# A change to a kernel

A Trainium2 kernel in raw Bass. Each change is traced through the code before it is run; then its result is given, and at the end why.

## The inputs

The reference program's inputs, by name, type and shape:

~~~text
x: float32 [128, 64, 128]
ctx_1024: float32 [128, 64, 128]
itok_BxS_0_4095: int32 [128, 64]
itok_BxS_0_511: int32 [128, 64]
L0_xattn_Wq: float32 [128, 128]
L0_xattn_bq: float32 [128]
L0_xattn_Wk: float32 [128, 128]
L0_xattn_bk: float32 [128]
L0_xattn_Wv: float32 [128, 128]
L0_xattn_bv: float32 [128]
L0_xattn_Wo: float32 [128, 128]
L0_xattn_bo: float32 [128]
L0_ffn_w1: float32 [512, 128]
L0_ffn_b1: float32 [512]
L0_ffn_w2: float32 [128, 512]
L0_ffn_b2: float32 [128]
L1_xattn_Wq: float32 [128, 128]
L1_xattn_bq: float32 [128]
L1_xattn_Wk: float32 [128, 128]
L1_xattn_bk: float32 [128]
L1_xattn_Wv: float32 [128, 128]
L1_xattn_bv: float32 [128]
L1_xattn_Wo: float32 [128, 128]
L1_xattn_bo: float32 [128]
L1_ffn_sim_matrix: float32 [128, 16]
L1_ffn_gates: float32 [16]
L1_ffn_q_proj: float32 [16, 128, 128]
L1_ffn_k_proj: float32 [16, 128, 128]
L1_ffn_v_proj: float32 [16, 128, 128]
L1_ffn_o_proj: float32 [16, 128, 128]
L2_xattn_Wq: float32 [128, 128]
L2_xattn_Wkv: float32 [16, 128]
L2_xattn_Wc: float32 [128, 128]
L2_ffn_attn_nw: float32 [128]
L2_ffn_attn_nb: float32 [128]
L2_ffn_wg: float32 [128, 8]
L2_ffn_inter_w: float32 [8, 128, 512]
L2_ffn_inter_b: float32 [8, 512]
L2_ffn_output_w: float32 [8, 512, 128]
L2_ffn_output_b: float32 [8, 128]
L2_ffn_res_inter_w: float32 [128, 512]
L2_ffn_res_inter_b: float32 [512]
L2_ffn_res_output_w: float32 [512, 128]
L2_ffn_res_output_b: float32 [128]
L2_ffn_res_coef: float32 [128, 2]
L3_xattn_kv_pos_ids: int32 [64]
L3_xattn_Wq: float32 [128, 128]
L3_xattn_Wkv: float32 [128, 256]
L3_xattn_Wo: float32 [128, 128]
L3_ffn_W_in: float32 [128, 512]
L3_ffn_b_in: float32 [512]
L3_ffn_W_out: float32 [512, 128]
L3_ffn_b_out: float32 [128]
~~~

## The kernel

This version passes the check below. Parts that the changes do not touch are left out, as marked.

~~~python
from contextlib import ExitStack
from collections import namedtuple
import concourse.bass as bass
import numpy as np
from concourse import mybir
ALU = mybir.AluOpType
ACT = mybir.ActivationFunctionType
AX_X = mybir.AxisListType.X
F32 = mybir.dt.float32
BF16 = mybir.dt.bfloat16
I32 = mybir.dt.int32
P = 128
D = 128
S = 64
H = 16
HD = D // H
TG = 4
GT = TG * P
# ... lines 19 to 32 left out
class Chain:
    def __init__(self, eng, sem, i=None, per=0):
        self.eng, self.sem, self.i, self.per, self.n = eng, sem, i, per, 0
    def did(self, ins):
        ins.then_inc(self.sem, 1)
        self.n += 1
        return self.n
    def wait(self, n=None):
        n = self.n if n is None else n
        self.eng.wait_ge(self.sem, n if self.i is None else self.per * self.i + n)
    def close(self):
        assert self.i is None or self.per == self.n, f"a round has {self.n} steps, not {self.per}"
def wait(eng, sem, value):
    if not isinstance(value, int) or value > 0:
        eng.wait_ge(sem, value)
def settle(eng, k):
    eng.sem_inc(k.settled, 1)
def pipeline(eng, count, parts, unroll=2, behind=2):
# ... lines 51 to 89 left out
        last = dve.tensor_scalar(h[:, j, :], k.x[:, t, :], k.mv[:, t, 0:1], k.rstd[:, bass.ds(t, 1)],
                                 ALU.subtract, ALU.mult)
# ... lines 92 to 103 left out
        last = dve.bn_aggr(k.mvn[:, u, j, :], k.bn6[:, u, j, :])
# ... lines 105 to 123 left out
    chain = Chain(dve, s.stats_chain, g, tiles)
# ... lines 125 to 129 left out
        last = dve.bn_aggr(k.mvn[:, par, j, :], k.bn6[:, par, j, :])
# ... lines 131 to 149 left out
        last = pe.transpose(out[:, P * j:P * j + P], src[:, j, :], k.ident[:, :])
# ... lines 151 to 187 left out
def phase_l0_attention(nc, k):
    d = k.dram
    with ExitStack() as ctx:
        def sb(name, shape, dt=F32):
            return ctx.enter_context(nc.sbuf_tensor(f"l0a_{name}", shape, dt))
# ... lines 193 to 205 left out
        hT = sb("hT", [P, GT])
        e = sb("e", [P, 2, GT])
        r = sb("r", [P, 2, GT])
        qk = sb("qk", [P, 2, TG, D])
# ... lines 210 to 215 left out
        turn_bank, k_bank, v_bank, q_bank = k.psum[0:4]
# ... lines 217 to 291 left out
        def _(act):
# ... lines 293 to 295 left out
            def norm(g, m):
                wait(act, s.hT_psum, g)
                settle(act, k)
                for j in range(TG):
                    t = TG * g + j
                    last = act.activation(h[:, j, :], k.x[:, bass.ds(t, 1), :], ACT.Identity, bias=shift[:, bass.ds(t, 1)],
                                          scale=k.rstd[:, bass.ds(t, 1)])
# ... lines 303 to 398 left out
def phase_l0_ffn(nc, k):
    d = k.dram
    FC = F0 // P
    RING4 = 4
    with ExitStack() as ctx:
        def sb(name, shape, dt=F32):
            return ctx.enter_context(nc.sbuf_tensor(f"l0f_{name}", shape, dt))
# ... lines 406 to 487 left out
        def _(act):
# ... lines 489 to 492 left out
            def copy_qT(g, m):
# ... lines 494 to 496 left out
                act.copy(qT[:, m % 2, :], psb[4][:, 0:GT]).then_inc(s.qT_ready, 1)
            def gelu(g, m):
                wait(act, s.q2_ready, g - 3)
                for j in range(TG):
                    act.wait_ge(s.h_psum, TG * g + j + 1)
                    act.activation(h2[:, m, j, :], ps[j], ACT.Gelu, scale=sx[:, m, STEP, j:j + 1]).then_inc(s.gelu_ready, 1)
# ... lines 503 to 510 left out
            def scale(g, m):
# ... lines 512 to 523 left out
        def _(pool):
# ... lines 525 to 530 left out
            def add_bias(g, m):
# ... lines 532 to 534 left out
                pool.tensor_tensor(x, x, b2[:, :].unsqueeze(1).to_broadcast([P, TG, D]), ALU.add).then_inc(s.biased, 1)
# ... lines 536 to 547 left out
        def _(dve):
# ... lines 549 to 554 left out
            for n, (w, wq, count) in enumerate(((w1f[:, :], w1[:, :], F0 * D), (w2f[:, :], w2[:, :, :].rearrange("p c n -> p (c n)"), F0 * D))):
# ... lines 556 to 561 left out
                chain.wait(chain.did(dve.tensor_scalar(w, w, ROUND, 1.0, ALU.subtract, ALU.min)))
                dve.tensor_scalar(wq, w, -1.0, None, ALU.max).then_inc(s.w_ready, 1)
# ... lines 564 to 573 left out
            def quantise_x(g, m):
# ... lines 575 to 590 left out
                dve.tensor_scalar(q[:, m % 2], hq[:, :, :], ROUND, ROUND, ALU.add, ALU.subtract).then_inc(s.q_ready, 1)
# ... lines 592 to 602 left out
            def quantise_h(g, m):
                dve.wait_ge(s.scaled, g + 1)
                wait(dve, s.q2T_psum, g - 1)
                dve.tensor_scalar(q2[:, m % 2], h2[:, m], ROUND, ROUND, ALU.add, ALU.subtract).then_inc(s.q2_ready, 1)
# ... lines 607 to 627 left out
def attention_core(nc, k, name, r, softmax_scale, wo_name, mask=None, bo=None):
    assert k.NT % TG == 0
    with ExitStack() as ctx:
        def sb(n, shape, dt=F32):
            return ctx.enter_context(nc.sbuf_tensor(f"{name}_{n}", shape, dt))
# ... lines 633 to 655 left out
        def _(pool):
# ... lines 657 to 660 left out
            def prepare(t, j):
# ... lines 662 to 666 left out
                pool.tensor_tensor(kbd[:, par],
                                   r.kT[:, bass.ds(P * t, P)].rearrange("p (b n) -> p b n", b=2).unsqueeze(2).to_broadcast([P, 2, 4, S]),
                                   k.headmask.unsqueeze(1).unsqueeze(3).to_broadcast([P, 2, 4, S]), ALU.mult).then_inc(s.q_ready, 1)
            def add_bias(t, j):
                if bo and j == TG - 1:
                    settle(pool, k)
                    x = k.x[:, bass.ds(t - TG + 1, TG), :]
                    pool.tensor_tensor(x, x, orow[:, :].unsqueeze(1).to_broadcast([P, TG, D]), ALU.add).then_inc(s.biased, TG)
# ... lines 675 to 732 left out
        def _(act):
            def copy_pT(t, j):
                act.wait_ge(s.pT_psum, t + 1)
                wait(act, s.o_psum, t - 1)
                act.copy(pT[:, j % 2].rearrange("p a n -> p (a n)"), k.banks[:, 4:6, :].rearrange("p a n -> p (a n)")).then_inc(s.pT_ready, 1)
            def exp(t, j):
                act.wait_ge(s.centred, t + 1)
                all_heads = prob[:, j % 2].rearrange("p a n -> p (a n)")
                act.activation(all_heads, all_heads, ACT.Exp, scale=softmax_scale).then_inc(s.exp_ready, 1)
            act.activation(never[:, :], k.ident, ACT.Copy, scale=NEG).then_inc(s.never_ready, 1)
            act.wait_ge(s.cleared, 1)
            def copy_q(t, j):
                wait(act, s.score_psum, t - 1)
                settle(act, k)
                act.copy(qT[:, j % 2], r.qT[:, bass.ds(P * t, P)]).then_inc(s.qT_ready, 1)
# ... lines 748 to 759 left out
        def _(dve):
            dve.wait_ge(s.weights, 16 * 2)
            def centre(t, j):
# ... lines 763 to 767 left out
                dve.tensor_tensor(prob[:, par].rearrange("p (a b) n -> p a b n", a=4), scores,
                                  top[:, :].rearrange("p (a b) -> p a b", a=4).unsqueeze(3).to_broadcast([P, 4, 4, S]),
                                  ALU.subtract).then_inc(s.centred, 1)
# ... lines 771 to 807 left out
class AttentionCore:
    def __init__(self, nc, k, ctx, s, name, softmax_scale, bias=None, v_pairs=H // 2):
        def sb(n, shape, dt=F32):
            return ctx.enter_context(nc.sbuf_tensor(f"{name}_{n}", shape, dt))
        self.k, self.s, self.scale, self.bias, self.v_pairs = k, s, softmax_scale, bias, v_pairs
# ... lines 813 to 878 left out
    def exp(self, act, t, r):
# ... lines 880 to 882 left out
        act.activation(all_heads, all_heads, ACT.Exp, scale=self.scale).then_inc(s.exp_ready, 1)
# ... lines 884 to 889 left out
    def centre(self, dve, t, r):
# ... lines 891 to 895 left out
        dve.tensor_tensor(self.prob[:, r % 2], self.scores, self.top[:, :].unsqueeze(2).to_broadcast([P, H, S]),
                          ALU.subtract).then_inc(s.centred, 1)
# ... lines 898 to 921 left out
        chain = Chain(dve, s.stats_chain, tile, 1)
# ... lines 923 to 932 left out
    def add_bias(self, pool, t, r):
        k, s = self.k, self.s
        if self.bias is not None and r % TG == TG - 1:
# ... lines 936 to 938 left out
            pool.tensor_tensor(x, x, self.bias.unsqueeze(1).to_broadcast([P, TG, D]), ALU.add).then_inc(s.biased, TG)
# ... lines 940 to 948 left out
def phase_l1_attention(nc, k):
    with ExitStack() as ctx:
        def sb(name, shape, dt=F32):
            return ctx.enter_context(nc.sbuf_tensor(f"l1a_{name}", shape, dt))
        s = sems(nc, ctx, "l1a", CORE_SEMS + "var_ready std_ready rstd_ready bk_ready cleared ctx_loaded hT_psum hT_ready q_psum k_psum v_psum row_psum row_ready")
        orow = sb("orow", [P, D])
        core = AttentionCore(nc, k, ctx, s, "l1a", float(HD) ** -0.5, orow[:, :])
# ... lines 956 to 961 left out
        hT = sb("hT", [P, GT])
# ... lines 963 to 966 left out
        def _(sp):
            for n, name in enumerate("qkv"):
                sp.dma_start(w[:, n, :], k.dram[f"L1_xattn_W{name}T"]).then_inc(s.weights, 16)
            for n, name in enumerate("qk"):
# ... lines 971 to 985 left out
        def _(pe):
            pe.wait_ge(s.weights, WEIGHTS)
            pe.matmul(hq_bank[:, 0:D], bv[:, 0:1].to_broadcast([P, P]), core.wo[:, :], start=True, stop=True).then_inc(s.row_psum, 1)
            pe.wait_ge(s.row_ready, 1)
            pe.wait_ge(s.cleared, 1)
            def feed(t, r):
# ... lines 992 to 1001 left out
                elif j == 2:
                    pe.wait_ge(s.hT_ready, at + TG)
                    pe.matmul(hq_bank, w[:, 0, :], hT[:, :], start=True, stop=True).then_inc(s.q_psum, TG)
# ... lines 1005 to 1011 left out
            pipeline(pe, k.NT, [(4, lambda t, r: core.score(pe, t, r, k.causalb[:, 0:S])), (5, lambda t, r: core.turn(pe, t, r)),
                                (7, lambda t, r: core.project(pe, t, r)), (6, lambda t, r: core.weigh(pe, t, r)), (0, feed)],
                     unroll=RING, behind=8)
        @block.scalar
        def _(act):
            finish_stats_act(act, k, s)
            act.wait_ge(s.bk_ready, 1)
            def spread_k(t, r, slots):
# ... lines 1020 to 1023 left out
                for n in slots:
                    last = act.activation(core.kbd[:, u, n, :], k_bank, ACT.Identity, bias=bk[:, n:n + 1], scale=k.headmask8[:, n:n + 1])
                return last
            def feed(t, r):
# ... lines 1028 to 1031 left out
                elif j == 1:
                    act.wait_ge(s.hT_psum, at + TG)
                    wait(act, s.q_psum, at)
                    act.copy(hT[:, :], hq_bank).then_inc(s.hT_ready, TG)
# ... lines 1036 to 1040 left out
                else:
                    act.wait_ge(s.v_psum, at + TG)
                    wait(act, s.o_psum, at - TG)
                    for p in range(2):
                        half = slice(64 * p, 64 * p + 64)
                        last = act.copy(core.v_slots(u, p), hq_bank[half, :].rearrange("k (m e n) -> k m e n", e=2, n=HD))
                    last.then_inc(s.v_ready, TG)
            pipeline(act, k.NT, [(5, lambda t, r: core.copy_pT(act, t, r)), (4, lambda t, r: core.exp(act, t, r)), (0, feed)],
                     unroll=RING, behind=8)
        @block.vector
        def _(dve):
# ... lines 1052 to 1056 left out
            def feed(t, r):
                j, u = r % TG, r // TG
                at = t - j
                if j == 0:
                    wait(dve, s.hT_psum, at)
                    for n in range(TG):
                        last = dve.tensor_scalar(h[:, n, :], k.x[:, bass.ds(t + n, 1), :], k.mv[:, bass.ds(t + n, 1), 0],
                                                 k.rstd[:, bass.ds(t + n, 1)], ALU.subtract, ALU.mult)
                    last.then_inc(s.x_read, TG)
            pipeline(dve, k.NT, [(4, lambda t, r: core.centre(dve, t, r)), (6, lambda t, r: core.normalise(dve, t, r)),
                                 (7, lambda t, r: core.new_x(dve, t, r)), (0, feed)], unroll=RING, behind=8)
def first_max(dve, chain, z, count, w):
    shape = [P, z.shape[1], z.shape[2]]
    chain.wait(chain.did(dve.tensor_reduce(w.top, z, AX_X, ALU.max)))
    chain.wait(chain.did(dve.tensor_tensor(w.hot, z, w.top.unsqueeze(2).to_broadcast(shape), ALU.is_equal)))
    chain.wait(chain.did(dve.tensor_tensor(w.hot, w.hot, count.unsqueeze(1).to_broadcast(shape), ALU.mult)))
    chain.wait(chain.did(dve.tensor_reduce(w.index, w.hot, AX_X, ALU.min)))
    chain.wait(chain.did(dve.tensor_tensor(w.hot, count.unsqueeze(1).to_broadcast(shape),
                                           w.index.unsqueeze(2).to_broadcast(shape), ALU.is_equal)))
def weave(eng, count, deepest, step, unroll=2, behind=2):
    start = deepest + behind
    start += (count - start) % unroll
    def run(n, turn):
        step(n, lambda lag: (turn - lag) % unroll, lambda lag: not isinstance(n, int) or 0 <= n - lag < count)
# ... lines 1081 to 1088 left out
def phase_l1_ffn(nc, k):
    E = 16
    CHUNKS = 8
    EC = E // CHUNKS
    PAIRS = E // 2
    HT = GT // 2
    RING_S = 2
    NB = 8
    with ExitStack() as ctx:
        def sb(name, shape, dt=F32):
# ... lines 1099 to 1110 stand in the diff
        rnorm = sb("rnorm", [P, k.NT])
        lift = sb("lift", [P, k.NT])
        h = sb("h", [P, TG, D])
        hT = sb("hT", [P, 2, GT + HT])
        z = sb("z", [P, TG, E])
        gw = sb("gw", [P, 5, TG, E])
        g1 = sb("g1", [P, 6, TG])
        rw = sb("rw", [P, TG, 32])
# ... lines 1119 to 1127 stand in the diff
        aoT = sb("aoT", [P, 2, GT])
# ... lines 1129 to 1141 stand in the diff
            sp.dma_start(sim[:, 0, :], k.dram["L1_ffn_sim_matrix"]).then_inc(s.gate_weights, 16)
# ... lines 1143 to 1149 stand in the diff
                sp.dma_start(flat(w[:, n]), k.dram[f"L1_ffn_{name}_proj"]).then_inc(s.weights, 16)
            def spread(g, m):
# ... lines 1152 to 1157 stand in the diff
                for c in range(CHUNKS):
                    wait(sp, s.ae_ready, E * (g - 2) + EC * (c + 1))
                    sp.dma_start(rwb[:, m, EC * c:EC * c + EC, :],
                                 shares[bass.ds(g * E + EC * c, EC), :].unsqueeze(0).to_broadcast([P, EC, GT]))\
                        .then_inc(rwb_loaded[c], 16)
# ... lines 1163 to 1167 left out
        def _(pe):
            pe.wait_ge(s.gate_weights, 16 * 2)
            pe.wait_ge(s.w_chain, 1)
            pe.matmul(h_bank[:, 0:E], k.ones, sim[:, 1, :], start=True, stop=True).then_inc(s.sim_sums, 1)
            pe.wait_ge(s.sim_root, 1)
            def turn(g):
                pe.wait_ge(s.h_ready, g + 1)
                wait(pe, s.rwT_ready, g)
                four_transposes(pe, k, h_bank, h).then_inc(s.hT_psum, 1)
# ... lines 1177 to 1183 stand in the diff
                pe.transpose(h_bank[:, 0:P], rw[:, :, :].rearrange("p t e -> p (t e)"), k.ident).then_inc(s.rwT_psum, 1)
            def product(n, left, right, p, first=False):
                return pe.matmul(prods[:, n, :], left, right, start=(p == 0 and first), stop=(p == PAIRS - 1), skip_group_check=True)
            def qkv(g, p):
                at, sm = 2 * p % NB, p % RING_S
                e1, e2 = 2 * p, 2 * p + 1
                pe.wait_ge(s.parts_ready, 2 * (PAIRS * g + p + 1))
# ... lines 1191 to 1213 stand in the diff
                wait(pe, s.xn_ready, g - 1)
                pe.matmul(att_bank, k.identb[:, :], k.causal2b[:, :], start=True, stop=False, skip_group_check=True)
                for j in range(TG):
                    last = pe.matmul(att_bank[:, P * j:P * j + P], qk[:, 2 * (j // 2), P * (j % 2):P * (j % 2) + P],
                                     qk[:, 2 * (j // 2) + 1, P * (j % 2):P * (j % 2) + P],
# ... lines 1219 to 1229 left out
            def out(g, e):
                pe.wait_ge(s.ae_ready, E * g + e + 1)
                if e == 0:
                    wait(pe, s.yT_ready, g)
                pe.matmul(out_bank, w[:, 1, e, :], feed[:, e % NB, :], start=(e == 0), stop=(e == E - 1)).then_inc(s.y_psum, 1)
# ... lines 1235 to 1238 left out
            def step(n, m, live):
                for p in range(PAIRS):
# ... lines 1241 to 1252 left out
                for e in range(E):
# ... lines 1254 to 1261 left out
        def _(act):
# ... lines 1263 to 1266 left out
            act.activation(sim[:, 1, :], h_bank[:, 0:E], ACT.Sqrt).then_inc(s.sim_root, 1)
            act.activation(gates[:, :], gates[:, :], ACT.Sigmoid).then_inc(s.sigmoid, 1)
            act.wait_ge(s.rstd_ready, 2)
            def norm(g):
                wait(act, s.hT_psum, g)
                for j in range(TG):
                    t = TG * g + j
                    last = act.activation(h[:, j, :], k.x[:, bass.ds(t, 1), :].rearrange("p a c -> p (a c)"), ACT.Identity,
                                          bias=lift[:, bass.ds(t, 1)], scale=k.rstd[:, bass.ds(t, 1)])
                last.then_inc(s.h_ready, 1)
# ... lines 1277 to 1284 stand in the diff
                act.copy(rwT[:, :], h_bank[:, 0:P]).then_inc(s.rwT_ready, 1)
            def gate_exp(g):
                act.wait_ge(s.shift_ready, g + 1)
                act.activation(gw[:, 0].rearrange("p t e -> p (t e)"), gw[:, 0].rearrange("p t e -> p (t e)"), ACT.Exp)\
                    .then_inc(s.gate_exp, 1)
# ... lines 1290 to 1297 stand in the diff
            def exp(g):
                act.wait_ge(s.c_ready, g + 1)
                wait(act, s.pT_psum, g)
                for j in range(TG):
                    last = act.activation(prob[:, j, :], att_bank[:, P * j:P * j + P], ACT.Exp, bias=c1[:, 1, j:j + 1],
                                          scale=float(D) ** -0.5, accum_out=c1[:, 2, j:j + 1])
                last.then_inc(s.exp_ready, 1)
            def scale(g):
                act.wait_ge(s.rec_ready, g + 1)
                for j in range(TG):
                    last = act.activation(prob[:, j, :], prob[:, j, :], ACT.Copy, scale=c1[:, 3, j:j + 1])
                last.then_inc(s.p_ready, 1)
            def copy_pT(g):
                act.wait_ge(s.pT_psum, g + 1)
                act.copy(pT[:, :, :].rearrange("p t n -> p (t n)"), att_bank).then_inc(s.pT_ready, 1)
            def copy_ao(g, m):
                act.wait_ge(s.ao_psum, g + 1)
                wait(act, s.ae_ready, E * (g - 1))
                act.copy(aoT[:, m, :], att_bank).then_inc(s.ao_ready, 1)
            def copy_yT(g):
# ... lines 1318 to 1324 stand in the diff
                    exp(n - 2)
                if live(0):
                    copy_hT(n, m(0))
                if live(2):
                    scale(n - 2)
# ... lines 1330 to 1341 left out
        @block.vector
        def _(dve):
            first_top, first_index, second_top, second_index, inactive, rec = (g1[:, n, :] for n in range(6))
            shifted, first_hot, second_hot, rest, active = (gw[:, n] for n in range(5))
# ... lines 1346 to 1352 stand in the diff
            chain.wait(chain.did(dve.tensor_tensor(rnorm[:, :], rnorm[:, :], k.mv[:, :, 1], ALU.mult)))
            dve.tensor_scalar(rnorm[:, :], rnorm[:, :], float(D), 1e-12, ALU.mult, ALU.add).then_inc(s.norm_var, 1)
            dve.wait_ge(s.sim_root, 1)
            chain.wait(chain.did(dve.reciprocal(sim[:, 1, :], sim[:, 1, :])))
            chain.did(dve.tensor_tensor(sim[:, 2, :], sim[:, 0, :], sim[:, 1, :], ALU.mult))
# ... lines 1358 to 1364 left out
            def gate(g, chain, part):
                go = lambda ins: chain.wait(chain.did(ins))
                if part == 0:
                    dve.wait_ge(s.logit_psum, g + 1)
                    go(dve.tensor_tensor(z[:, :, :], h_bank[:, 0:TG * E].rearrange("p (t e) -> p t e", e=E),
                                         wide(rnorm[:, bass.ds(TG * g, TG)]), ALU.mult))
                    go(dve.tensor_tensor(z[:, :, :], z[:, :, :], every(gates[:, :]), ALU.subtract))
# ... lines 1372 to 1376 left out
                elif part == 3:
# ... lines 1378 to 1383 left out
                    dve.tensor_tensor(shifted, shifted, wide(first_top), ALU.subtract).then_inc(s.shift_ready, 1)
# ... lines 1385 to 1387 left out
                elif part == 5:
                    dve.wait_ge(s.gate_exp, g + 1)
                    go(dve.tensor_tensor(shifted, shifted, active, ALU.mult))
                    go(dve.tensor_reduce(rec, shifted, AX_X, ALU.add))
                    go(dve.reciprocal(rec, rec))
# ... lines 1393 to 1408 stand in the diff
                    dve.wait_ge(s.hT_ready, g + 1)
                if 2 * p < NB:
# ... lines 1411 to 1441 stand in the diff
                if e < NB:
                    dve.wait_ge(s.qkv_psum, upto(PAIRS * (g + 1) + (E - NB + e) // 2 + 1, PAIRS * k.NG))
                else:
                    dve.wait_ge(s.y_psum, E * g + e - NB + 1)
                dve.tensor_tensor(feed[:, e % NB, :], aoT[:, m, :], rwb[:, m, e, :], ALU.mult).then_inc(s.ae_ready, 1)
# ... lines 1447 to 1459 left out
                dve.tensor_tensor(k.xn[:, m], k.x[:, bass.ds(TG * g, TG), :], att_bank.rearrange("p (t c) -> p t c", c=D), ALU.add)\
                    .then_inc(s.xn_ready, 1)
                dve.wait_ge(s.xn_ready, g + 1)
                stats_of_xn(dve, k, s, g, m, TG)
# ... lines 1464 to 1475 stand in the diff
                        normalise(n - 2)
# ... lines 1477 to 1483 stand in the diff
                    if e == 6 and live(1):
                        join(n - 1)
                    if e == 10 and live(3):
                        new_x(n - 3, m(3))
# ... lines 1488 to 1490 left out
def phase_l2_attention(nc, k):
    with ExitStack() as ctx:
        def sb(name, shape, dt=F32):
            return ctx.enter_context(nc.sbuf_tensor(f"l2c_{name}", shape, dt))
        s = sems(nc, ctx, "l2a", CORE_SEMS + "var_ready std_ready rstd_ready cleared shift_ready ctx_loaded h_ready hT_psum hT_ready "
                 "q_psum q_copied choice_psum hot_chain hot_ready kvw_ready hotT_psum hotT_ready k_psum v_psum v_copied")
        core = AttentionCore(nc, k, ctx, s, "l2a", float(HD) ** -0.5, v_pairs=2)
        wq = sb("wq", [P, D])
# ... lines 1499 to 1502 left out
        hT = sb("hT", [P, GT])
# ... lines 1504 to 1520 left out
        def _(sp):
            for dst, name in ((wq, "L2_xattn_WqT"), (wkv, "L2_xattn_WkvT"), (core.wo, "L2_xattn_WcT")):
# ... lines 1523 to 1538 left out
        def _(pe):
# ... lines 1540 to 1545 left out
            def queries(at, u):
                pe.wait_ge(s.hT_ready, at + TG)
                pe.matmul(q_bank, wq[:, :], hT[:, :], start=True, stop=True).then_inc(s.q_psum, TG)
# ... lines 1549 to 1582 left out
        def _(act):
            finish_stats_act(act, k, s)
            act.wait_ge(s.shift_ready, 1)
            def norm(at, u):
                wait(act, s.hT_psum, at)
                settle(act, k)
                for n in range(TG):
                    last = act.activation(h[:, n, :], k.x[:, bass.ds(at + n, 1), :], ACT.Identity, bias=shift[:, bass.ds(at + n, 1)],
                                          scale=k.rstd[:, bass.ds(at + n, 1)])
                last.then_inc(s.h_ready, TG)
            def copy_hT(at, u):
                act.wait_ge(s.hT_psum, at + TG)
                wait(act, s.q_psum, at)
                act.copy(hT[:, :], q_bank).then_inc(s.hT_ready, TG)
            def copy_q(at, u):
# ... lines 1598 to 1600 left out
                act.copy(q[:, u, :], q_bank).then_inc(s.q_copied, TG)
            def copy_kvw(at, u):
                act.wait_ge(s.choice_psum, at + TG)
                wait(act, s.k_psum, at)
                act.copy(vw[:, :, :], kvw[:, :, HD:2 * HD])
                act.copy(kw[:, :, :, :], kvw[:, :, 0:HD].unsqueeze(2).to_broadcast([P, TG, H, HD])).then_inc(s.kvw_ready, TG)
            def copy_hotT(at, u):
                act.wait_ge(s.hotT_psum, at + TG)
                wait(act, s.k_psum, at)
                act.copy(hotT[:, :], c_bank).then_inc(s.hotT_ready, TG)
# ... lines 1611 to 1622 left out
        def _(dve):
# ... lines 1624 to 1627 left out
            def choose(at, u):
                go = lambda ins: ins.then_inc(s.hot_chain, 1)
# ... lines 1630 to 1665 left out
def l3_projections(nc, k, r, kept):
    NP = k.NT + 1
    RING4 = 4
    with ExitStack() as ctx:
        def sb(name, shape, dt=F32):
            return ctx.enter_context(nc.sbuf_tensor(f"l3p_{name}", shape, dt))
# ... lines 1672 to 1675 left out
        wq = sb("wq", [P, 2 * D])
        wk = sb("wk", [P, 2 * D])
# ... lines 1678 to 1694 left out
        hT = sb("hT", [P, 2, GT])
# ... lines 1696 to 1698 left out
        h_bank, qT_bank, k_bank, swapped_bank, v_bank, trig_bank = (k.psum[n] for n in (0, 1, 4, 5, 6, 7))
# ... lines 1700 to 1721 left out
        def _(pe):
# ... lines 1723 to 1727 left out
            def keys(g, m):
# ... lines 1729 to 1731 left out
                pe.matmul(swapped_bank, wk[:, D:2 * D], ctxT[:, m % 2, :], start=True, stop=True).then_inc(s.k_psum, 1)
# ... lines 1733 to 1739 left out
            def turn(g, m):
                pe.wait_ge(s.h_ready, g + 1)
                wait(pe, s.hT_ready, g)
                four_transposes(pe, k, h_bank, h).then_inc(s.hT_psum, 1)
            def queries(g, m):
                pe.wait_ge(s.hT_ready, g + 1)
# ... lines 1746 to 1756 left out
        def _(act):
# ... lines 1758 to 1761 left out
            act.copy(key_trig[:, :, :].rearrange("p a n -> p (a n)"), trig_bank[:, 0:2 * P]).then_inc(s.rows_ready, 1)
# ... lines 1763 to 1765 left out
            def norm(g, m):
                act.wait_ge(s.shift_ready, g + 1)
                wait(act, s.hT_psum, g)
                for j in range(TG):
                    last = act.activation(h[:, j, :], k.x[:, TG * g + j, :], ACT.Identity, bias=shift[:, m % 2, j:j + 1],
                                          scale=rstd[:, m % 2, j:j + 1])
                last.then_inc(s.h_ready, 1)
            def copy_hT(g, m):
                act.wait_ge(s.hT_psum, g + 1)
                wait(act, s.q_psum, g - 1)
                act.copy(hT[:, m % 2, :], h_bank).then_inc(s.hT_ready, 1)
            def store_v(g, m):
                act.wait_ge(s.v_psum, g + 1)
                act.copy(r.v2[:, SG * g:SG * g + SG, :], v_bank.rearrange("p (q n) -> p q n", n=S)).then_inc(s.v_stored, 1)
            def store_q(g, m):
                act.wait_ge(s.qT_psum, g + 1)
                act.copy(r.qT[:, GT * g:GT * g + GT], qT_bank).then_inc(s.q_stored, 1)
            each_group(act, [(1, norm), (0, store_v), (1, copy_hT), (2, store_q), (0, root)])
        @block.vector
        def _(dve):
# ... lines 1786 to 1788 left out
            go = lambda ins: chain.wait(chain.did(ins))
# ... lines 1790 to 1832 left out
            def rope_k(g, m):
# ... lines 1834 to 1836 left out
                for a, (src, dst) in enumerate(((k_bank, out), (swapped_bank, k_part[:, :]))):
                    dve.tensor_tensor(dst.rearrange("p (q n) -> p q n", n=S), src.rearrange("p (q n) -> p q n", n=S),
                                      key_trig[:, a, 0:S].unsqueeze(1).to_broadcast([P, SG, S]), ALU.mult).then_inc(s.k_chain, 1)
# ... lines 1840 to 1860 left out
def phase_l3_attention(nc, k, kept):
    with ExitStack() as ctx:
# ... lines 1863 to 1872 left out
        def distance(act, t, par):
# ... lines 1874 to 1876 left out
            act.activation(off[:, par], middle[:, :], ACT.Abs, bias=r.segments[:, bass.ds(t, 1)], scale=-1.0).then_inc(measured, 1)
# ... lines 1878 to 1888 left out
def phase_l3_ffn(nc, k):
    FC = F0 // P
    with ExitStack() as ctx:
        def sb(name, shape, dt=F32):
            return ctx.enter_context(nc.sbuf_tensor(f"l3f_{name}", shape, dt))
        w = namedtuple("L3Ffn", "in_T win wout scale b_in b_out most inv hidden")(
            in_T=sb("in_T", [P, FC, D]), win=sb("win", [P, FC, P], BF16), wout=sb("wout", [P, FC, D]),
            scale=sb("scale", [P, 4, FC]), b_in=sb("b_in", [P, FC]), b_out=sb("b_out", [P, D]),
# ... lines 1897 to 1908 left out
def l3_ffn_scales(nc, k, w):
    FC = F0 // P
    PIECES = 4
    TP = k.NT // PIECES
    with ExitStack() as ctx:
        s = sems(nc, ctx, "l3s", "var_ready std_ready rstd_ready weights w_chain ends_chain win_ready win_psum most_ready all_ready")
# ... lines 1915 to 1937 left out
        def _(dve):
# ... lines 1939 to 1947 left out
            dve.tensor_tensor(ends[:, :, :], ends[:, :, :], both(k.mv[:, :, 0]), ALU.subtract).then_inc(s.ends_chain, 1)
# ... lines 1949 to 1955 left out
            go = lambda ins: chain.wait(chain.did(ins))
            dve.wait_ge(s.weights, 16 * 4)
            for n, m in enumerate((w.in_T, w.wout)):
                whole = m[:, :, :]
                wide = lambda ap: ap.unsqueeze(2).to_broadcast([P, FC, D])
                amax, scale = w.scale[:, 2 * n, :], w.scale[:, 2 * n + 1, :]
# ... lines 1962 to 1973 left out
def l3_ffn_up(nc, k, w):
    FC = F0 // P
    with ExitStack() as ctx:
        def sb(name, shape, dt=F32):
            return ctx.enter_context(nc.sbuf_tensor(f"l3u_{name}", shape, dt))
# ... lines 1979 to 2001 left out
        def _(act):
            act.wait_ge(s.scale_ready, 1)
            def split(g, m):
                act.wait_ge(s.hT_psum, g + 1)
                wait(act, s.f_psum, FC * (g - 1))
                act.copy(high[:, m, :], ps[m]).then_inc(s.high_ready, 1)
            def gelu(g, m):
                for c in range(FC):
                    act.wait_ge(s.f_psum, FC * g + c + 1)
                    settle(act, k)
                    act.activation(w.hidden[:, c, bass.ds(GT * g, GT)], ps[4 + c], ACT.Gelu,
                                   bias=w.b_in[:, c:c + 1], scale=w.scale[:, 0, c:c + 1]).then_inc(s.f_ready, 1)
# ... lines 2014 to 2018 left out
        def _(dve):
            chain = Chain(dve, s.scale_chain)
            activation_scale(dve, chain, w, 0)
            dve.tensor_scalar(w.scale[:, 0, :], w.scale[:, 0, :], w.inv[:, 0:1], None, ALU.mult).then_inc(s.scale_ready, 1)
            chain.wait(chain.did(dve.tensor_scalar(gain[:, :], k.rstd[:, :], w.most[:, 0:1], None, ALU.mult)))
            def lower(g, m):
                dve.wait_ge(s.high_ready, g + 1)
                dve.tensor_tensor(low[:, m, :], ps[m], high[:, m, :], ALU.subtract).then_inc(s.split_ready, 1)
            def quantise(g, m):
# ... lines 2028 to 2034 left out
                dve.tensor_scalar(h[:, m], h[:, m], ROUND, ROUND, ALU.add, ALU.subtract).then_inc(s.h_ready, 1)
# ... lines 2036 to 2044 left out
def l3_ffn_down(nc, k, w):
    FC = F0 // P
    with ExitStack() as ctx:
        def sb(name, shape, dt=F32):
            return ctx.enter_context(nc.sbuf_tensor(f"l3d_{name}", shape, dt))
# ... lines 2050 to 2076 left out
        def _(act):
            act.wait_ge(s.scale_ready, 1)
            def levels(g, m):
                wait(act, s.y_psum, g - 1)
                settle(act, k)
                act.activation(f[:, m], w.hidden[:, :, bass.ds(GT * g, GT)], ACT.Identity, bias=half_up[:, 0:1],
                               scale=w.most[:, 1:2]).then_inc(s.rounded, 1)
            pipeline(act, k.NG, [(0, levels)])
        @block.vector
        def _(dve):
# ... lines 2087 to 2089 left out
            def quantise(g, m):
                dve.wait_ge(s.rounded, g + 1)
                dve.tensor_scalar(f[:, m], f[:, m], ROUND, None, ALU.subtract).then_inc(s.f_ready, 1)
# ... lines 2093 to 2099 left out
EXPERTS = 8
# ... lines 2101 to 2105 left out
def phase_l2_ffn(nc, k, kept):
    FC = F0 // P
    with ExitStack() as ctx:
        def sb(name, shape, dt=F32):
            return ctx.enter_context(nc.sbuf_tensor(f"l2f_{name}", shape, dt))
# ... lines 2111 to 2116 left out
def l2_ffn_gate(nc, k, w):
    FC = F0 // P
    N = EXPERTS + 2
    RING4 = 4
    with ExitStack() as ctx:
        def sb(name, shape, dt=F32):
            return ctx.enter_context(nc.sbuf_tensor(f"l2g_{name}", shape, dt))
# ... lines 2124 to 2132 left out
        both = sb("both", [P, k.NT])
# ... lines 2134 to 2181 left out
        def _(pe):
# ... lines 2183 to 2207 left out
            def count(g, m):
# ... lines 2209 to 2212 left out
                E = EXPERTS
# ... lines 2214 to 2224 left out
        def _(act):
# ... lines 2226 to 2229 left out
            def scale(g, m):
# ... lines 2231 to 2354 left out
def l2_ffn_experts(nc, k, w):
    FC = F0 // P
# ... lines 2357 to 2359 left out
    with ExitStack() as ctx:
        def sb(name, shape, dt=F32):
            return ctx.enter_context(nc.sbuf_tensor(f"l2e_{name}", shape, dt))
# ... lines 2363 to 2409 left out
        def _(act):
            def scale(n, m):
# ... lines 2412 to 2469 left out
    at, columns = 0, {}
# ... lines 2471 to 2474 left out
def build_program(nc, dram, tokens):
    NT = tokens // P
    with ExitStack() as ctx:
# ... lines 2478 to 2481 left out
        k.rstd = ctx.enter_context(nc.sbuf_tensor("rstd", [P, NT], F32))
# ... lines 2483 to 2505 left out
        k.before = constant("before")
# ... lines 2507 to 2517 left out
        k.banks = ctx.enter_context(nc.psum_tensor("banks", [P, 8, BANK], F32))
# ... lines 2519 to 2603 left out
~~~

## The check

Each version is built for the chip and then run in the instruction-level simulator with its race detector on. The run must end, and the outputs must be finite and agree with the reference within bounds. A version can fail by a data race, a semaphore race, a deadlock, NaN or inf, wrong values, a read of memory that it has not written, or a refusal by the build. The simulator fills memory that was never written with NaN and refuses most reads of bytes that still belong to an earlier tile.

## Change 1, to the kernel above

~~~diff
--- before.py
+++ after.py
@@ -1099,12 +1099,13 @@
             return ctx.enter_context(nc.sbuf_tensor(f"l1f_{name}", shape, dt))
         s = sems(nc, ctx, "l1f", X_SEMS + "gate_weights qk_weights weights w_chain sim_sums sim_root sigmoid norm_var norm_std h_ready hT_psum hT_ready "
                  "logit_psum g_chain gate_exp shift_ready rw_ready rwT_psum rwT_ready rw_stored "
-                 "rwb0 rwb1 rwb2 rwb3 rwb4 rwb5 rwb6 rwb7 mixes_chain mixes_ready parts_ready sums_ready qkv_psum ends_copied join_chain "
+                 "rwb0 rwb1 rwb2 rwb3 rwb4 rwb5 rwb6 rwb7 mixes_chain mixes_ready parts_ready sums_ready qkv_psum ends_copied join_chain sum_chain wv_minus_ready "
                  "q_joined v_copied score_psum c_chain c_ready exp_ready rec_ready p_ready pT_psum pT_ready ao_psum ao_ready ae_ready y_psum yT_ready yt_psum")
         rwb_loaded = (s.rwb0, s.rwb1, s.rwb2, s.rwb3, s.rwb4, s.rwb5, s.rwb6, s.rwb7)
         w = sb("w", [P, 2, E, D])
         wq = sb("wq", [P, PAIRS, D])
         wk = sb("wk", [P, PAIRS, D])
+        wv_minus = sb("wv_minus", [P, PAIRS, D])
         mixes = sb("mixes", [P, 5, PAIRS, D])
         sim = sb("sim", [P, 3, E])
         gates = sb("gates", [P, E])
@@ -1119,9 +1120,7 @@
         rwT = sb("rwT", [P, P])
         rwb = sb("rwb", [P, 2, E, GT])
         feed = sb("feed", [P, NB, GT])
-        apart = sb("apart", [P, RING_S, GT])
-        along = sb("along", [P, RING_S, GT])
-        trace = sb("trace", [P, RING_S, HT])
+        sums = sb("sums", [P, RING_S, 4, HT])
         qk = sb("qk", [P, 4, HT])
         prob = sb("prob", [P, TG, P])
         c1 = sb("c1", [P, 4, TG])
@@ -1129,13 +1128,14 @@
         pT = h
         joint = prob
         v, yT = k.xb[:, 0], k.xb[:, 1]
-        wq_odd = rwb[:, 1, 0:2, :].rearrange("p e n -> p (e n)")
+        wq_even = rwb[:, 1, 0:2, :].rearrange("p e n -> p (e n)")
         wk_even = rwb[:, 1, 2:4, :].rearrange("p e n -> p (e n)")
         shares = nc.dram_tensor("l1f_shares", (k.NG * E, GT), F32, kind="Internal").ap()
         ps = k.psum
         h_bank, att_bank, v_bank, out_bank = ps[0:4]
         prods = k.banks[:, 4:8, :].rearrange("p b (s n) -> p (b s) n", n=HT)
-        M5, M4, M3, M2, M7, M6, M1 = range(7)
+        M2, M6, M5, M7, M3, M4, M1 = range(7)
+        W1_MINUS, T1, T2, T3_MINUS, T4_MINUS = range(5)
         block = ctx.enter_context(nc.Block())
         @block.sync
         def _(sp):
@@ -1143,7 +1143,7 @@
             sp.dma_start(gates[:, :], k.dram["L1_ffn_gates"]).then_inc(s.gate_weights, 16)
             flat = lambda ap: ap.rearrange("p a c -> p (a c)")
             half = PAIRS * D
-            for even, odd, name in ((flat(wq[:, :, :]), wq_odd, "q"), (wk_even, flat(wk[:, :, :]), "k")):
+            for even, odd, name in ((wq_even, flat(wq[:, :, :]), "q"), (wk_even, flat(wk[:, :, :]), "k")):
                 sp.dma_start(even, k.dram[f"L1_ffn_{name}_proj"][:, 0:half]).then_inc(s.qk_weights, 16)
                 sp.dma_start(odd, k.dram[f"L1_ffn_{name}_proj"][:, half:2 * half]).then_inc(s.qk_weights, 16)
             for n, name in enumerate("vo"):
@@ -1152,6 +1152,7 @@
                 sp.wait_ge(s.rwT_ready, g + 1)
                 if isinstance(g, int) and g == 1:
                     sp.wait_ge(s.mixes_ready, 1)
+                    sp.wait_ge(s.wv_minus_ready, 1)
                 for j in range(TG):
                     sp.dma_start(shares[bass.ds(g * E, E), P * j:P * j + P], rwT[32 * j:32 * j + E, :]).then_inc(s.rw_stored, 16)
                 sp.wait_ge(s.rw_stored, 16 * TG * (g + 1))
@@ -1177,7 +1178,7 @@
             def logits(g, m):
                 pe.wait_ge(s.hT_ready, g + 1)
                 for j in range(TG):
-                    last = pe.matmul(h_bank[:, E * j:E * j + E], hT[:, m, P * j:P * j + P], sim[:, 2, :], start=True, stop=True)
+                    last = pe.matmul(h_bank[:, E * j:E * j + E], hT[:, m, HT + (P * j + HT) % GT:HT + (P * j + HT) % GT + P], sim[:, 2, :], start=True, stop=True)
                 last.then_inc(s.logit_psum, 1)
             def turn_rw(g):
                 pe.wait_ge(s.rw_ready, g + 1)
@@ -1191,23 +1192,25 @@
                 if p == 0:
                     pe.wait_ge(s.weights, 16 * 2)
                     pe.wait_ge(s.mixes_ready, 1)
+                    pe.wait_ge(s.wv_minus_ready, 1)
                     wait(pe, s.q_joined, g)
                     wait(pe, s.v_copied, g)
-                product(M3, mixes[:, 1, p, :], feed[:, at, 0:HT], p, True)
-                product(M4, mixes[:, 2, p, :], feed[:, at, HT:GT], p, True)
-                for j in range(TG):
-                    pe.matmul(v_bank[:, D * j:D * j + D], feed[:, at, P * j:P * j + P], w[:, 0, e1 if j < TG // 2 else e2, :],
+                product(M1, mixes[:, W1_MINUS, p, :], feed[:, at, 0:HT], p, True)
+                product(M4, mixes[:, T4_MINUS, p, :], feed[:, at, HT:GT], p, True)
+                for j in range(TG):
+                    first, c = j < TG // 2, P * j
+                    pe.matmul(v_bank[:, D * j:D * j + D], feed[:, at, c:c + P], wv_minus[:, p, :] if first else w[:, 0, e2, :],
                               start=(p == 0 and j == 0), stop=False, skip_group_check=True)
                 for j in range(TG):
-                    c = (P * j + HT) % GT
-                    pe.matmul(v_bank[:, D * j:D * j + D], feed[:, at + 1, c:c + P], w[:, 0, e2 if j < TG // 2 else e1, :],
+                    first, c = j < TG // 2, (P * j + HT) % GT
+                    pe.matmul(v_bank[:, D * j:D * j + D], feed[:, at + 1, c:c + P], w[:, 0, e2 if first else e1, :],
                               start=False, stop=(p == PAIRS - 1), skip_group_check=True)
+                product(M2, wq[:, p, :], feed[:, at + 1, HT:GT], p, True)
                 pe.wait_ge(s.sums_ready, PAIRS * g + p + 1)
-                product(M6, mixes[:, 3, p, :], apart[:, sm, 0:HT], p, True)
-                product(M7, mixes[:, 4, p, :], apart[:, sm, HT:GT], p)
-                product(M5, wk[:, p, :], along[:, sm, 0:HT], p)
-                product(M2, wq[:, p, :], along[:, sm, HT:GT], p)
-                product(M1, mixes[:, 0, p, :], trace[:, sm, :], p, True).then_inc(s.qkv_psum, 1)
+                product(M7, mixes[:, T3_MINUS, p, :], sums[:, sm, 0, :], p, True)
+                product(M5, mixes[:, T1, p, :], sums[:, sm, 1, :], p)
+                product(M6, mixes[:, T2, p, :], sums[:, sm, 2, :], p)
+                product(M3, wk[:, p, :], sums[:, sm, 3, :], p).then_inc(s.qkv_psum, 1)
             def score(g):
                 pe.wait_ge(s.q_joined, g + 1)
                 wait(pe, s.ao_ready, g)
@@ -1277,8 +1280,9 @@
             def copy_hT(g, m):
                 act.wait_ge(s.hT_psum, g + 1)
                 wait(act, s.parts_ready, 2 * PAIRS * (g - 1))
-                act.copy(hT[:, m, 0:GT], h_bank)
-                act.copy(hT[:, m, GT:GT + HT], h_bank[:, 0:HT]).then_inc(s.hT_ready, 1)
+                act.copy(hT[:, m, GT:GT + HT], h_bank[:, 0:HT])
+                act.copy(hT[:, m, HT:GT], h_bank[:, HT:GT])
+                act.activation(hT[:, m, 0:HT], h_bank[:, 0:HT], ACT.Copy, scale=-1.0).then_inc(s.hT_ready, 1)
             def copy_rwT(g):
                 act.wait_ge(s.rwT_psum, g + 1)
                 wait(act, s.rw_stored, 16 * TG * g)
@@ -1290,8 +1294,7 @@
             def copy_ends(g):
                 act.wait_ge(s.qkv_psum, PAIRS * (g + 1))
                 wait(act, s.score_psum, g)
-                act.copy(qk[:, 0, :], prods[:, M1, :])
-                act.copy(qk[:, 1:3, :], prods[:, M5:M4 + 1, :]).then_inc(s.ends_copied, 1)
+                act.copy(qk[:, 1, :], prods[:, M1, :]).then_inc(s.ends_copied, 1)
             def copy_v(g):
                 wait(act, s.ao_psum, g)
                 act.copy(v[:, :, :].rearrange("p t c -> p (t c)"), v_bank).then_inc(s.v_copied, 1)
@@ -1318,7 +1321,16 @@
                 act.wait_ge(s.y_psum, E * (g + 1))
                 wait(act, s.yt_psum, g)
                 act.copy(yT[:, :, :].rearrange("p t n -> p (t n)"), out_bank).then_inc(s.yT_ready, 1)
+            def minus():
+                flat = lambda ap: ap.rearrange("p a c -> p (a c)")
+                act.wait_ge(s.qk_weights, 16 * 4)
+                act.activation(flat(mixes[:, W1_MINUS]), wq_even, ACT.Copy, scale=-1.0)
+                act.wait_ge(s.weights, 16 * 2)
+                act.activation(wv_minus[:, :, :], w[:, 0].rearrange("p (a b) c -> p a b c", b=2)[:, :, 0, :], ACT.Copy, scale=-1.0)\
+                    .then_inc(s.wv_minus_ready, 1)
             def step(n, m, live):
+                if isinstance(n, int) and n == 1:
+                    minus()
                 if live(0):
                     norm(n)
                 if live(2):
@@ -1346,7 +1358,7 @@
             wide = lambda ap: ap.unsqueeze(2).to_broadcast([P, TG, E])
             every = lambda ap: ap.unsqueeze(1).to_broadcast([P, TG, E])
             finish_stats_dve(dve, k, s)
-            chain = Chain(dve, s.w_chain)
+            start = chain = Chain(dve, s.w_chain)
             dve.wait_ge(s.gate_weights, 16 * 2)
             chain.wait(chain.did(dve.tensor_tensor(sim[:, 1, :], sim[:, 0, :], sim[:, 0, :], ALU.mult)))
             chain.wait(chain.did(dve.tensor_tensor(rnorm[:, :], k.rstd[:, :], k.rstd[:, :], ALU.mult)))
@@ -1393,16 +1405,16 @@
                     wait(dve, s.rwT_psum, g)
                     dve.tensor_tensor(rw[:, :, 0:E], shifted, wide(rec), ALU.mult).then_inc(s.rw_ready, 1)
                     chain.close()
-            def mix():
+            def mix(chain):
                 flat = lambda ap: ap.rearrange("p a c -> p (a c)")
-                q_even, k_odd = flat(wq[:, :, :]), flat(wk[:, :, :])
+                q_odd, k_odd = flat(wq[:, :, :]), flat(wk[:, :, :])
                 dve.wait_ge(s.qk_weights, 16 * 4)
-                dve.tensor_tensor(flat(mixes[:, 1]), wk_even, k_odd, ALU.subtract)
-                dve.tensor_tensor(flat(mixes[:, 2]), wq_odd, q_even, ALU.subtract)
-                dve.tensor_tensor(flat(mixes[:, 3]), q_even, wk_even, ALU.add)
-                dve.tensor_tensor(flat(mixes[:, 4]), wq_odd, k_odd, ALU.add)
-                dve.tensor_tensor(flat(mixes[:, 0]), q_even, k_odd, ALU.add).then_inc(s.mixes_ready, 1)
-            def parts(g, m, p):
+                go = lambda ins: chain.wait(chain.did(ins))
+                go(dve.tensor_tensor(flat(mixes[:, T1]), wk_even, wq_even, ALU.subtract))
+                go(dve.tensor_tensor(flat(mixes[:, T2]), k_odd, flat(mixes[:, T1]), ALU.subtract))
+                dve.tensor_tensor(flat(mixes[:, T4_MINUS]), q_odd, flat(mixes[:, T2]), ALU.subtract)
+                dve.tensor_tensor(flat(mixes[:, T3_MINUS]), wk_even, k_odd, ALU.subtract).then_inc(s.mixes_ready, 1)
+            def own_parts(g, m, p):
                 at = 2 * p % NB
                 dve.wait_ge(rwb_loaded[p], 16 * (g + 1))
                 if p == 0:
@@ -1411,31 +1423,42 @@
                     wait(dve, s.y_psum, E * (g - 2) + E - NB + 2 * p + 2)
                 else:
                     wait(dve, s.qkv_psum, PAIRS * g + p - NB // 2 + 1)
+                two = lambda ap: ap.rearrange("p (s n) -> p s n", n=HT)
+                halves = rwb[:, m, 2 * p:2 * p + 2, :].rearrange("p e (s n) -> p (e s) n", n=HT)
+                dve.tensor_tensor(two(feed[:, at, :]), two(hT[:, m, 0:GT]), halves[:, 0:4:3, :], ALU.mult).then_inc(s.parts_ready, 1)
+            def cross_parts(g, m, p):
+                at = 2 * p % NB
                 halves = rwb[:, m, 2 * p:2 * p + 2, :].rearrange("p e (s n) -> p (e s) n", n=HT)
                 two = lambda ap: ap.rearrange("p (s n) -> p s n", n=HT)
-                dve.tensor_tensor(two(feed[:, at, :]), two(hT[:, m, 0:GT]), halves[:, 0:4:3, :], ALU.mult).then_inc(s.parts_ready, 1)
                 dve.tensor_tensor(two(feed[:, at + 1, :]), two(hT[:, m, HT:GT + HT]), halves[:, 1:3, :], ALU.mult)\
                     .then_inc(s.parts_ready, 1)
-            def sums(g, p):
+            def first_sums(g, p):
                 at, sm = 2 * p % NB, p % RING_S
                 dve.wait_ge(s.parts_ready, 2 * (PAIRS * g + p + 1))
                 wait(dve, s.qkv_psum, PAIRS * g + p - RING_S + 1)
-                dve.tensor_tensor(apart[:, sm, :], feed[:, at + 1, :], feed[:, at, :], ALU.subtract)
-                dve.tensor_tensor(along[:, sm, 0:HT], feed[:, at, 0:HT], feed[:, at + 1, HT:GT], ALU.add)
-                dve.tensor_tensor(along[:, sm, HT:GT], feed[:, at, HT:GT], feed[:, at + 1, 0:HT], ALU.add)
-                dve.tensor_tensor(trace[:, sm, :], feed[:, at, 0:HT], feed[:, at, HT:GT], ALU.add).then_inc(s.sums_ready, 1)
+                two = lambda ap: ap.rearrange("p (s n) -> p s n", n=HT)
+                dve.tensor_tensor(sums[:, sm, 0:2, :], two(feed[:, at, :]), two(feed[:, at + 1, :])[:, 0:1, :].to_broadcast([P, 2, HT]),
+                                  ALU.add).then_inc(s.sum_chain, 1)
+            def second_sum(g, p):
+                at, sm = 2 * p % NB, p % RING_S
+                dve.wait_ge(s.sum_chain, 2 * (PAIRS * g + p) + 1)
+                dve.tensor_tensor(sums[:, sm, 2, :], sums[:, sm, 1, :], feed[:, at, 0:HT], ALU.add).then_inc(s.sum_chain, 1)
+            def third_sum(g, p):
+                at, sm = 2 * p % NB, p % RING_S
+                dve.wait_ge(s.sum_chain, 2 * (PAIRS * g + p) + 2)
+                dve.tensor_tensor(sums[:, sm, 3, :], feed[:, at + 1, HT:GT], sums[:, sm, 2, :], ALU.subtract).then_inc(s.sums_ready, 1)
             def join(g):
                 dve.wait_ge(s.ends_copied, g + 1)
                 wait(dve, s.pT_psum, g)
                 two = lambda ap: ap.rearrange("p (s a) n -> p s (a n)", s=2)
-                dve.tensor_tensor(two(joint[:, :, :]), prods[:, M7:M6 + 1, :], qk[:, 0:1, :].to_broadcast([P, 2, HT]), ALU.add)\
+                dve.tensor_tensor(qk[:, 0:4:3, :], prods[:, M2:M6 + 1, :], qk[:, 1:2, :].to_broadcast([P, 2, HT]), ALU.add)\
                     .then_inc(s.join_chain, 1)
-                dve.tensor_tensor(qk[:, 1:3, :], prods[:, M3:M2 + 1, :], qk[:, 1:3, :], ALU.add)
                 dve.wait_ge(s.join_chain, 2 * g + 1)
-                dve.tensor_tensor(two(joint[:, :, :]), two(joint[:, :, :]), prods[:, M4:M3 + 1, :], ALU.add).then_inc(s.join_chain, 1)
+                dve.tensor_tensor(two(joint[:, :, :]), prods[:, M5:M7 + 1, :], qk[:, 3:4, :].to_broadcast([P, 2, HT]), ALU.add)\
+                    .then_inc(s.join_chain, 1)
                 dve.wait_ge(s.join_chain, 2 * g + 2)
-                dve.tensor_tensor(qk[:, 0:4:3, :], two(joint[:, :, :]), prods[:, M5:M2 + 1:M2 - M5, :], ALU.subtract)\
-                    .then_inc(s.q_joined, 1)
+                dve.tensor_tensor(qk[:, 1:3, :], prods[:, M3:M4 + 1, :], two(joint[:, :, :]), ALU.add)
+                dve.tensor_tensor(qk[:, 3, :], prods[:, M5, :], two(joint[:, :, :])[:, 1, :], ALU.add).then_inc(s.q_joined, 1)
             def weigh_ao(g, m, e):
                 if e == 0:
                     dve.wait_ge(s.ao_ready, g + 1)
@@ -1464,12 +1487,17 @@
             def step(n, m, live):
                 chain = Chain(dve, s.g_chain, n, 24)
                 if isinstance(n, int) and n == 1:
-                    mix()
+                    mix(start)
                 for p in range(PAIRS):
                     if live(1):
-                        parts(n - 1, m(1), p)
                         if p > 0:
-                            sums(n - 1, p - 1)
+                            first_sums(n - 1, p - 1)
+                        own_parts(n - 1, m(1), p)
+                        if p > 0:
+                            second_sum(n - 1, p - 1)
+                        cross_parts(n - 1, m(1), p)
+                        if p > 0:
+                            third_sum(n - 1, p - 1)
                     if p == 2 and live(2):
                         centre(n - 2)
                     if p == 4 and live(2):
@@ -1477,7 +1505,9 @@
                     if 3 <= p <= 7 and live(0):
                         gate(n, chain, p - 3)
                 if live(1):
-                    sums(n - 1, PAIRS - 1)
+                    first_sums(n - 1, PAIRS - 1)
+                    second_sum(n - 1, PAIRS - 1)
+                    third_sum(n - 1, PAIRS - 1)
                 if live(0):
                     gate(n, chain, 5)
                 for e in range(E):
~~~

### Trace

1. The diff, hunk by hunk.
- Declarations: semaphores `sum_chain` and `wv_minus_ready`; buffer `wv_minus` [P,8,128]; `sums` [P,2,4,256] replaces `apart`, `along`, `trace`; `wq_odd` becomes `wq_even` in `rwb[:, 1, 0:2]`; product slots renumbered in banks 4 to 7; names for the `mixes` slots.
- SP: q halves loaded the other way round; `spread(1)` also waits for `wv_minus_ready`.
- PE: `logits` reads shifted `hT` columns; `qkv` has new operands, order and start flags.
- ACT: `copy_hT` stores [-h0, h1, h0]; `copy_ends` copies one product; new `minus` at n == 1.
- DVE: `mix` chained on `w_chain`; parts and sums split and interleaved; `join` rewritten.

2. `logits` columns. With HT=256 and GT=512, `HT + (P*j + HT) % GT` gives 512, 640, 256, 384 for j = 0..3. `copy_hT` puts h0 at 512:768, h1 at 256:512, -h0 at 0:256. The four slices are h0 low, h0 high, h1 low, h1 high, and 640+128 = 768 is the row's end. Is the old `hT[m]` still being read when it is rewritten? DVE reads end with `parts_ready` at 2*8*(g-1), which `copy_hT` waits for. The PE reads of `logits(g-2)` precede the matmul that raises `hT_psum` to g+1, and the Trainium skill (TensorE) says MATMULs complete in program order. `hT_ready` sits on the last of three ACT writes, in a strict FIFO engine. Closed.

3. Contents of `feed`. `halves` is (e1h0, e1h1, e2h0, e2h1). `own_parts` uses 0 and 3 with hT[0:512] = [-h0, h1]: feed[at] = [-a, d], where a = h0·e1 and d = h1·e2. `cross_parts` uses 1 and 2 with hT[256:768] = [h1, h0]: feed[at+1] = [c, b], where c = h1·e1 and b = h0·e2. Wanted: Q0 = qe a + qo b, K0 = ke a + ko b, Q1 = qe c + qo d, K1 = ke c + ko d.

4. Weights and sums. SP now loads qe into `wq_even` and qo into `wq`; ke is in `wk_even`, ko in `wk`. T1 = ke-qe; T2 = ko-T1 = ko-ke+qe; T4_MINUS = qo-ko+ke-qe; T3_MINUS = ke-ko; W1_MINUS = -qe. `first_sums` adds c to both halves: sums0 = c-a, sums1 = c+d. `second_sum` gives c+d-a. `third_sum` gives b-c-d+a.
Products: M1 = (-qe)(-a) = qe a; M4 = (qo-ko+ke-qe)d; M2 = qo b; M7 = (ke-ko)(c-a); M5 = (ke-qe)(c+d); M6 = (ko-ke+qe)(c+d-a); M3 = ko(b-c-d+a).

5. `join` arithmetic. Slots: M2=0, M6=1, M5=2, M7=3, M3=4, M4=5, M1=6. First instruction: qk0 = M2+M1 = Q0, qk3 = M6+M1 = qe(c+d)+(ko-ke)(c+d-a). Second: joint0 = M5+qk3 = ko(c+d-a)+ke a; joint1 = M7+qk3 = qe(c+d)+(ko-ke)d. Third: qk1 = M3+joint0 = ke a+ko b = K0; qk2 = M4+joint1 = qe c+qo d = Q1. Fourth: qk3 = M5+joint1 = ke c+ko d = K1. `score` takes 2*(j//2) as Q and the next as K, which fits.

6. V path. j = 0,1: (-a) times `wv_minus` = a·Ve1, plus feed[at+1] at columns 256 and 384 (b) with `w[:, 0, e2]`. j = 2,3: d with e2, plus columns 0 and 128 (c) with e1. `wv_minus` takes b=0 of the split E axis, the even experts, shape [P,8,128] on both sides. Right.

7. Start flags. Do two groups in one bank clear each other? At p=0 the order is M1 (bank 7, start), M4 (bank 6, start), M2 (bank 4, start), M7 (bank 5, start), then M5 (bank 5), M6 (bank 4), M3 (bank 6) without start. The skill's PSUM page states that `first_mm` clears the whole bank's bits and a later write without it overwrites where the bit is clear. Each bank has exactly one start, on its first matmul, on disjoint columns. For p=1..7 all accumulate. Closed.

8. Reuse of banks 4 to 7. `qkv(g,0)` waits `q_joined` ≥ g before M1. `q_joined` is on `join`'s last instruction, after all DVE bank reads; ACT's read of M1 is before `ends_copied`, for which `join` waits. `copy_ends` waits `qkv_psum` ≥ 8(g+1), now on M3, the last matmul of the pair. No engine shares a bank with another.

9. Hazards inside `join`. The Trainium skill (VectorE) warns that same-engine read-after-write needs a semaphore. qk3 is written, `join_chain` reaches 2g+1, and the wait precedes its read; joint likewise at 2g+2. The third writes qk1 and qk2 (qk1's reader has finished by the first wait); the fourth rewrites qk3, whose reader, the second, has finished. Two increments per group match 2g. Old qk is protected by `copy_ends` waiting `score_psum` ≥ g, and `prob` by `pT_psum` ≥ g. Each instruction has one PSUM input.

10. Interleaved sums. For g=0: p=0 runs own(0), cross(0), `parts_ready`=2. p=1: first_sums(0) waits 2, `sum_chain`=1; own(1); second_sum(0) waits 1, makes 2; cross(1); third_sum(0) waits 2, `sums_ready`=1. p=5: first_sums(4) waits `parts_ready` ≥ 10 and `qkv_psum` ≥ 3, which is pair 2 done, the former user of sm=0. The tail handles pair 7: waits 16, 15, 16 on their semaphores. At g=1, pair 0 waits 17 after 16 earlier increments. Right.
Can this order deadlock? own(4) waits `qkv_psum` ≥ 1, which needs third_sum(0), issued at p=1. own(7) waits 4, needing third_sum(3), issued at p=4. first_sums(p-1) needs pair p-3, summed at p-2. No cycle.

11. Could `feed` be overwritten before third_sum reads it? own(p+4) waits for `qkv(p)`, which waits for `sums_ready` of p. `cross_parts` has no wait of its own, yet own(p), earlier in DVE order, holds all waits for both slots. M2 reads feed[at+1] before the sums wait, but after `parts_ready` ≥ 2(8g+p+1). Closed.

12. Startup. `minus` waits `qk_weights` 64 (four DMAs) and `weights` 32 (two), both full totals. It writes mixes slot 0; DVE writes 1 to 4. PE waits both ready semaphores. Who protects `wq_even` from group 1's shares? `spread(1)` waits `mixes_ready` and `wv_minus_ready`; the latter is on the ACT instruction after the one reading `wq_even`, FIFO. PE's raw `wq` and `wk` reads follow `mixes_ready`, raised after DVE's wait for 64.
Cycle? `minus` is first in ACT's step 1 and needs only DMAs queued by SP before any spread. `spread(1)` needed ACT's step-1 `rwT_ready` anyway.

13. `mix(start)`. `start` keeps the first `w_chain` object with its running count, so later waits continue it. T1 to T2 and T2 to T4_MINUS are waited. Lines 1358 to 1364 are left out; no printed line contradicts this count. `step` makes a local `chain` on `g_chain`, with 24 per round untouched.

14. Legality and space. `activation` Copy with a float scale occurs elsewhere in the kernel. Shapes [P,2,256] agree through every broadcast. Space: +4096 (`wv_minus`) +8192 (`sums`) -10240 = +2048 bytes per partition. The total depends on left-out allocations; it cannot be formed, and remains the small residual risk.

15. Weighing. No fault was found in arithmetic, flags, counts or order. The riskiest new access is ACT's read of `wq_even` inside `rwb[:, 1]`, closed by `sp.wait_ge(s.wv_minus_ready, 1)`; next is the qk3 rewrite in `join`, closed by the wait for 2g+2. The forecast is a pass.

Verdict before the run: it passes the check (chance of passing: 90 in 100).

### Result

The version passed the check.

## Why change 1 passed

A near version failed with a data race:

~~~text
PsumBankConflict: PSUM bank conflict (core 0): PE WRITE(banks) and the earlier Activation READ(banks) both use PSUM bank 0, partitions 0-31, and nothing orders them: the earlier instruction is Activation instruction #767 and engine PE is only synchronized with Activation instructions through #766.
Prior Instruction I-8999 : ACT Activation out=[dt.float32@l1f_hT_set:[[1536, 128], [1, 256]]] in=[dt.float32@banks_set:[[4096, 128], [1, 256]], 0, -1, 0] func=ActivationFunctionType.Copy  update:S[l1f_hT_minus]++1
[cut]
~~~

From that version to this one:

~~~diff
--- before.py
+++ after.py
@@ -1100,5 +1100,5 @@
         s = sems(nc, ctx, "l1f", X_SEMS + "gate_weights qk_weights weights w_chain sim_sums sim_root sigmoid norm_var norm_std h_ready hT_psum hT_ready "
                  "logit_psum g_chain gate_exp shift_ready rw_ready rwT_psum rwT_ready rw_stored "
-                 "rwb0 rwb1 rwb2 rwb3 rwb4 rwb5 rwb6 rwb7 mixes_chain mixes_ready parts_ready sums_ready qkv_psum ends_copied join_chain hT_minus sum_chain wv_minus_ready "
+                 "rwb0 rwb1 rwb2 rwb3 rwb4 rwb5 rwb6 rwb7 mixes_chain mixes_ready parts_ready sums_ready qkv_psum ends_copied join_chain sum_chain wv_minus_ready "
                  "q_joined v_copied score_psum c_chain c_ready exp_ready rec_ready p_ready pT_psum pT_ready ao_psum ao_ready ae_ready y_psum yT_ready yt_psum")
         rwb_loaded = (s.rwb0, s.rwb1, s.rwb2, s.rwb3, s.rwb4, s.rwb5, s.rwb6, s.rwb7)
@@ -1282,6 +1282,6 @@
                 wait(act, s.parts_ready, 2 * PAIRS * (g - 1))
                 act.copy(hT[:, m, GT:GT + HT], h_bank[:, 0:HT])
-                act.copy(hT[:, m, HT:GT], h_bank[:, HT:GT]).then_inc(s.hT_ready, 1)
-                act.activation(hT[:, m, 0:HT], h_bank[:, 0:HT], ACT.Copy, scale=-1.0).then_inc(s.hT_minus, 1)
+                act.copy(hT[:, m, HT:GT], h_bank[:, HT:GT])
+                act.activation(hT[:, m, 0:HT], h_bank[:, 0:HT], ACT.Copy, scale=-1.0).then_inc(s.hT_ready, 1)
             def copy_rwT(g):
                 act.wait_ge(s.rwT_psum, g + 1)
@@ -1419,5 +1419,5 @@
                 dve.wait_ge(rwb_loaded[p], 16 * (g + 1))
                 if p == 0:
-                    dve.wait_ge(s.hT_minus, g + 1)
+                    dve.wait_ge(s.hT_ready, g + 1)
                 if 2 * p < NB:
                     wait(dve, s.y_psum, E * (g - 2) + E - NB + 2 * p + 2)
~~~

The easiest place to break is bank 0. `copy_hT` now reads `h_bank` three times, the third being `act.activation(hT[:, m, 0:HT], h_bank[:, 0:HT], ACT.Copy, scale=-1.0)`. Straight afterwards `logits` writes `h_bank[:, E * j:E * j + E]` behind the single wait `pe.wait_ge(s.hT_ready, g + 1)`. Because `hT_ready` is raised by that third read, PE starts writing only when every ACT read of the bank has finished; the skill's strict FIFO for ScalarE covers the two copies before it.

The near version raised `hT_ready` on the second copy and gave the negated read its own `hT_minus`. DVE waited for `hT_minus`, but `logits` did not. Its message names that read, with `update:S[l1f_hT_minus]++1`, as Activation #767, while PE was synchronised only through #766, likely the copy carrying `hT_ready`. The PE instruction is cut off; likely it is the first `logits` matmul.

The columns that `logits` takes from `hT` do not include the negated part, so the data looked ready; the bank was not free. The rule, from the message and the skill's PSUM page, is that two engines' accesses to one bank and quadrant must be ordered. The bank formulas, start flags and `join_chain` counts also hold.

On a chip. No chip run of this version is shown, and a pass in the simulator leaves that open.

The trace in hindsight. The forecast was right. Step 2 decided the relevant place: "`hT_ready` sits on the last of three ACT writes". It treated this as protection for `hT` and never named the bank 0 reads that the near version left exposed; step 15 ranked `wq_even` and qk3 as riskiest instead. Step 8's "No engine shares a bank with another" is false: PE writes and ACT reads bank 7 (M1 is slot 6), and PE writes and DVE reads banks 4, 5 and 6; waits order them. Step 11's "own(p+4) waits for `qkv(p)`" holds only for pairs 0 to 3; from group 1 on, the slots of pairs 4 to 7 are next written by `weigh_ao`, behind its `qkv_psum` wait. The result settles the space doubt of step 14 and the left-out `w_chain` lines of step 13.

To carry over. When a copy out of a PSUM bank gains another read, check that the semaphore the bank's next writer waits for covers the last read too, even if that writer does not need the data the read produces.
